# Rescheduling of the last tiles' top-k, attention, gathers and first residual add in the expert phase

A Trainium2 kernel in raw Bass, reviewed for correctness before it was run.

## The reference

~~~python
import numpy as np
import jax
import jax.numpy as jnp
def _softmax(x, axis=-1):
    return jax.nn.softmax(x, axis=axis)
def _gelu(x):
    return jax.nn.gelu(x, approximate=True)
def _silu(x):
    return jax.nn.silu(x)
def _sigmoid(x):
    return jax.nn.sigmoid(x)
def _layernorm(x, axis=-1, eps=1e-05):
    m = jnp.mean(x, axis=axis, keepdims=True)
    v = jnp.var(x, axis=axis, keepdims=True)
    return (x - m) / jnp.sqrt(v + eps)
def _scatter_add(tgt, idx, src, axis=0):
    return tgt.at[idx].add(src)
def _segment_sum(src, seg, n):
    return jax.ops.segment_sum(src, seg, n)
kernel_name = 'mk_prb_d1_jaxref_r8_b5fa3d'
def setup_inputs(seed: int=0):
    np.random.seed(seed)
    _w = jnp.asarray
    def _L0_attn_setup():
        import jax, jax.numpy as jnp
        import numpy as np
        import math
        D = 256
        K = 64
        NUM_HEADS = 32
        HEAD_DIM = K // NUM_HEADS
        SPARSITY = 0.1
        LN_EPS = 1e-05
        key = jax.random.key(seed)
        ks = jax.random.split(key, 12)
        B, S = (1, 128)
        sc = 0.02
        inp = {'x': jax.random.normal(ks[0], (B, S, D), dtype=jnp.float32), 'gamma': jnp.ones((D,), jnp.float32), 'beta': jnp.zeros((D,), jnp.float32), 'W1': jax.random.normal(ks[1], (128, D), jnp.float32) * sc, 'b1': jnp.zeros((128,), jnp.float32), 'W2': jax.random.normal(ks[2], (64, 128), jnp.float32) * sc, 'b2': jnp.zeros((64,), jnp.float32), 'W3': jax.random.normal(ks[3], (1, 64), jnp.float32) * sc, 'b3': jnp.zeros((1,), jnp.float32), 'Wqkv': jax.random.normal(ks[4], (3 * K, D), jnp.float32) * sc, 'bqkv': jnp.zeros((3 * K,), jnp.float32), 'Wout': jax.random.normal(ks[5], (D, K), jnp.float32) * sc, 'bout': jnp.zeros((D,), jnp.float32)}
        return inp
    _L0_attn_in = _L0_attn_setup()
    def _L0_ffn_setup():
        import jax, jax.numpy as jnp
        import numpy as np
        B, S, D = (4, 512, 256)
        E, K, I, J = (8, 2, 176, 704)
        CAP_FACTOR = 1.25
        STD = 0.02
        def _moe_routed(x_flat, router, w_up_gate, w_down):
            T, d = x_flat.shape
            logits = jnp.einsum('td,de->te', x_flat, router)
            topk_logits, sel = jax.lax.top_k(logits, K)
            cw = jax.nn.softmax(topk_logits, axis=-1).astype(x_flat.dtype)
            C = int(np.ceil(T * K / E * CAP_FACTOR))
            e_flat = sel.reshape(-1)
            oh = jax.nn.one_hot(e_flat, E, dtype=jnp.int32)
            pos_all = jnp.cumsum(oh, axis=0) - oh
            pos = jnp.take_along_axis(pos_all, e_flat[:, None], axis=1)[:, 0]
            valid = pos < C
            safe_pos = jnp.where(valid, pos, C)
            tok = jnp.repeat(jnp.arange(T), K)
            buf = jnp.zeros((E, C, d), x_flat.dtype).at[e_flat, safe_pos].set(x_flat[tok], mode='drop')
            gate_up = jnp.einsum('ecd,edm->ecm', buf, w_up_gate)
            gate, up = jnp.split(gate_up, [I], axis=-1)
            h = jax.nn.silu(gate) * up
            out_buf = jnp.einsum('eci,eid->ecd', h, w_down)
            gathered = out_buf[e_flat, jnp.minimum(safe_pos, C - 1)]
            gathered = gathered * valid[:, None].astype(x_flat.dtype)
            w = cw.reshape(-1)
            y = jnp.zeros((T, d), x_flat.dtype).at[tok].add(w[:, None] * gathered)
            return y
        def _shared_mlp(x_flat, shared_w_up_gate, shared_w_down):
            gu = jnp.einsum('td,dm->tm', x_flat, shared_w_up_gate)
            gate, up = jnp.split(gu, [J], axis=-1)
            return jnp.einsum('tm,md->td', jax.nn.silu(gate) * up, shared_w_down)
        key = jax.random.key(seed)
        kx, kr, ku, kd, ksu, ksd = jax.random.split(key, 6)
        x = jax.random.normal(kx, (B, S, D), dtype=jnp.float32)
        router = STD * jax.random.truncated_normal(kr, -3, 3, (D, E), dtype=jnp.float32)
        w_up_gate = STD * jax.random.truncated_normal(ku, -3, 3, (E, D, 2 * I), dtype=jnp.float32)
        w_down = STD * jax.random.truncated_normal(kd, -3, 3, (E, I, D), dtype=jnp.float32)
        shared_w_up_gate = STD * jax.random.truncated_normal(ksu, -3, 3, (D, 2 * J), dtype=jnp.float32)
        shared_w_down = STD * jax.random.truncated_normal(ksd, -3, 3, (J, D), dtype=jnp.float32)
        return {'x': x, 'router': router, 'w_up_gate': w_up_gate, 'w_down': w_down, 'shared_w_up_gate': shared_w_up_gate, 'shared_w_down': shared_w_down}
    _L0_ffn_in = _L0_ffn_setup()
    _d = {'L0_attn_x': _L0_attn_in['x'], 'L0_attn_gamma': _L0_attn_in['gamma'], 'L0_attn_beta': _L0_attn_in['beta'], 'L0_attn_W1': _L0_attn_in['W1'], 'L0_attn_b1': _L0_attn_in['b1'], 'L0_attn_W2': _L0_attn_in['W2'], 'L0_attn_b2': _L0_attn_in['b2'], 'L0_attn_W3': _L0_attn_in['W3'], 'L0_attn_b3': _L0_attn_in['b3'], 'L0_attn_Wqkv': _L0_attn_in['Wqkv'], 'L0_attn_bqkv': _L0_attn_in['bqkv'], 'L0_attn_Wout': _L0_attn_in['Wout'], 'L0_attn_bout': _L0_attn_in['bout'], 'L0_ffn_router': _L0_ffn_in['router'], 'L0_ffn_w_up_gate': _L0_ffn_in['w_up_gate'], 'L0_ffn_w_down': _L0_ffn_in['w_down'], 'L0_ffn_shared_w_up_gate': _L0_ffn_in['shared_w_up_gate'], 'L0_ffn_shared_w_down': _L0_ffn_in['shared_w_down']}
    _x0 = _d['L0_attn_x']
    _d['L0_attn_x'] = jax.random.normal(jax.random.fold_in(jax.random.key(seed), 1), (16, 256, 256), dtype=_x0.dtype)
    del _x0
    return _d
def reference(L0_attn_x, L0_attn_gamma, L0_attn_beta, L0_attn_W1, L0_attn_b1, L0_attn_W2, L0_attn_b2, L0_attn_W3, L0_attn_b3, L0_attn_Wqkv, L0_attn_bqkv, L0_attn_Wout, L0_attn_bout, L0_ffn_router, L0_ffn_w_up_gate, L0_ffn_w_down, L0_ffn_shared_w_up_gate, L0_ffn_shared_w_down):
    def _L0_attn_ref(x, gamma, beta, W1, b1, W2, b2, W3, b3, Wqkv, bqkv, Wout, bout):
        import jax, jax.numpy as jnp
        import numpy as np
        import math
        D = 256
        K = 64
        NUM_HEADS = 32
        HEAD_DIM = K // NUM_HEADS
        SPARSITY = 0.1
        LN_EPS = 1e-05
        B, S, d = x.shape
        mu = jnp.mean(x, -1, keepdims=True)
        var = jnp.var(x, -1, keepdims=True)
        xn = (x - mu) * jax.lax.rsqrt(var + LN_EPS) * gamma + beta
        h = jnp.einsum('bsd,fd->bsf', xn, W1)
        pair = jax.nn.relu(h[:, :, None, :] - h[:, None, :, :] + b1)
        pair = jax.nn.relu(jnp.einsum('bijf,gf->bijg', pair, W2) + b2)
        sim = jnp.einsum('bijg,og->bijo', pair, W3)[..., 0] + b3[0]
        diag = jnp.arange(S)
        sim = sim.at[:, diag, diag].set(0.0)
        k_sparse = max(1, int(S * SPARSITY))
        _, top_idx = jax.lax.top_k(sim, k_sparse)
        mask = jnp.full((B, S, S), -jnp.inf, dtype=x.dtype)
        bidx = jnp.arange(B)[:, None, None]
        iidx = jnp.arange(S)[None, :, None]
        mask = mask.at[bidx, iidx, top_idx].set(0.0)
        qkv = jnp.einsum('bsd,ed->bse', xn, Wqkv) + bqkv
        q, k, v = jnp.split(qkv, 3, axis=-1)
        def heads(t):
            return t.reshape(B, S, NUM_HEADS, HEAD_DIM).transpose(0, 2, 1, 3)
        q, k, v = (heads(q), heads(k), heads(v))
        scores = jnp.einsum('bhid,bhjd->bhij', q, k) / math.sqrt(HEAD_DIM)
        scores = scores + mask[:, None, :, :]
        attn = jax.nn.softmax(scores, axis=-1)
        ao = jnp.einsum('bhij,bhjd->bhid', attn, v)
        ao = ao.transpose(0, 2, 1, 3).reshape(B, S, K)
        out = jnp.einsum('bsk,dk->bsd', ao, Wout) + bout
        return x + out
    def _L0_ffn_ref(x, router, w_up_gate, w_down, shared_w_up_gate, shared_w_down):
        import jax, jax.numpy as jnp
        import numpy as np
        B, S, D = (4, 512, 256)
        E, K, I, J = (8, 2, 176, 704)
        CAP_FACTOR = 1.25
        STD = 0.02
        def _moe_routed(x_flat, router, w_up_gate, w_down):
            T, d = x_flat.shape
            logits = jnp.einsum('td,de->te', x_flat, router)
            topk_logits, sel = jax.lax.top_k(logits, K)
            cw = jax.nn.softmax(topk_logits, axis=-1).astype(x_flat.dtype)
            C = int(np.ceil(T * K / E * CAP_FACTOR))
            e_flat = sel.reshape(-1)
            oh = jax.nn.one_hot(e_flat, E, dtype=jnp.int32)
            pos_all = jnp.cumsum(oh, axis=0) - oh
            pos = jnp.take_along_axis(pos_all, e_flat[:, None], axis=1)[:, 0]
            valid = pos < C
            safe_pos = jnp.where(valid, pos, C)
            tok = jnp.repeat(jnp.arange(T), K)
            buf = jnp.zeros((E, C, d), x_flat.dtype).at[e_flat, safe_pos].set(x_flat[tok], mode='drop')
            gate_up = jnp.einsum('ecd,edm->ecm', buf, w_up_gate)
            gate, up = jnp.split(gate_up, [I], axis=-1)
            h = jax.nn.silu(gate) * up
            out_buf = jnp.einsum('eci,eid->ecd', h, w_down)
            gathered = out_buf[e_flat, jnp.minimum(safe_pos, C - 1)]
            gathered = gathered * valid[:, None].astype(x_flat.dtype)
            w = cw.reshape(-1)
            y = jnp.zeros((T, d), x_flat.dtype).at[tok].add(w[:, None] * gathered)
            return y
        def _shared_mlp(x_flat, shared_w_up_gate, shared_w_down):
            gu = jnp.einsum('td,dm->tm', x_flat, shared_w_up_gate)
            gate, up = jnp.split(gu, [J], axis=-1)
            return jnp.einsum('tm,md->td', jax.nn.silu(gate) * up, shared_w_down)
        b, s, d = x.shape
        x_flat = x.reshape(b * s, d)
        routed = _moe_routed(x_flat, router, w_up_gate, w_down)
        shared = _shared_mlp(x_flat, shared_w_up_gate, shared_w_down)
        return (routed + shared).reshape(b, s, d)
    x = L0_attn_x
    xn = _layernorm(x, axis=-1)
    x = x + _L0_attn_ref(xn, L0_attn_gamma, L0_attn_beta, L0_attn_W1, L0_attn_b1, L0_attn_W2, L0_attn_b2, L0_attn_W3, L0_attn_b3, L0_attn_Wqkv, L0_attn_bqkv, L0_attn_Wout, L0_attn_bout) + _L0_ffn_ref(xn, L0_ffn_router, L0_ffn_w_up_gate, L0_ffn_w_down, L0_ffn_shared_w_up_gate, L0_ffn_shared_w_down)
    return x
_drawn_inputs = setup_inputs
def setup_inputs(seed=0):
    import zlib
    import numpy as np
    out = dict(_drawn_inputs(seed))
    spreads = {'L0_attn_gamma': (1.0, 0.6),
     'L0_attn_beta': (0.0, 0.8),
     'L0_attn_b1': (0.0, 0.8),
     'L0_attn_b2': (0.0, 0.8),
     'L0_attn_bqkv': (0.0, 0.8),
     'L0_attn_bout': (0.0, 0.734)}
    factors = {'L0_attn_W1': 8.0,
     'L0_attn_W2': 8.0,
     'L0_attn_W3': 8.0,
     'L0_attn_Wqkv': 8.0,
     'L0_attn_Wout': 5.594,
     'L0_ffn_router': 8.0,
     'L0_ffn_w_up_gate': 8.0,
     'L0_ffn_w_down': 8.0,
     'L0_ffn_shared_w_up_gate': 4.22,
     'L0_ffn_shared_w_down': 4.214}
    for name, (base, spread) in spreads.items():
        noise = np.random.default_rng([zlib.crc32(name.encode()), seed]).standard_normal(out[name].shape)
        drawn = base * np.exp(spread * noise) if base else spread * noise
        out[name] = jnp.asarray(drawn.astype(out[name].dtype))
    for name, factor in factors.items():
        out[name] = (out[name] * factor).astype(out[name].dtype)
    return out
~~~

## The kernel before

This version passed the check below.

Parts that the change does not touch are left out, as marked.

~~~python
import concourse.bass as bass
from concourse import mybir
from contextlib import ExitStack
def lsn_attention_moe_block(
    nc: bass.Bass,
    x_d: bass.AP,
    gamma_d: bass.AP,
    beta_d: bass.AP,
    w1t_d: bass.AP,
    b1_d: bass.AP,
    w2t_d: bass.AP,
    b2_d: bass.AP,
    w3_d: bass.AP,
    b3_d: bass.AP,
    wqkvt_d: bass.AP,
    bqkv_d: bass.AP,
    woutt_d: bass.AP,
    bout_d: bass.AP,
    router_d: bass.AP,
    wug_d: bass.AP,
    wdn_d: bass.AP,
    swug_d: bass.AP,
    swdn_d: bass.AP,
    out_d: bass.AP,
):
# ... lines 26 to 28 left out
    ALU = mybir.AluOpType
    ACT = mybir.ActivationFunctionType
    AX = mybir.AxisListType.X
    ds = bass.ds
    P = 128
    NB, S, D = x_d.shape
    DC = D // P
    NT = NB * S // P
    HALVES = S // P
    F1, G2 = w2t_d.shape
    KD = woutt_d.shape[0]
    HEADS, HD = 32, KD // 32
    TOPK = max(1, int(S * 0.1))
    ROUNDS = (TOPK + 7) // 8
    EPS = 1e-5
    SCALE = float(HD) ** -0.5
    E = router_d.shape[1]
    TOKENS = NB * S
    CAP = -(-TOKENS * 2 * 5 // (E * 4))
    SLOTS = E * CAP
    I = wdn_d.shape[1]
    TAIL = 64
    IM = I - TAIL
    J = swdn_d.shape[0]
    JC = (J - TAIL) // P
    LOWEST = -3.0e38
    UNIT = 4
    STEP_ROWS = 2 * UNIT
    STEPS = P // STEP_ROWS
    BSTEPS = HALVES * STEPS
# ... lines 59 to 61 left out
    NPE = CAP // P
    GPE = NPE // 2
    GB = 2 * GPE
    CT = 4
    NCH = NT // CT
    BEHIND = 3
    XE = 4
    RING = 4
    AHEAD = 2
    x_t = x_d.rearrange("b (h p) d -> p (b h) d", p=P)
    out_t = out_d.rearrange("b (h p) d -> p (b h) d", p=P)
    kv_dram = nc.dram_tensor("kv_rows", (TOKENS, 2 * KD), f32, kind="Internal").ap()
    slot_dram = nc.dram_tensor("slot_inputs", (SLOTS, D), f32, kind="Internal").ap()
    xn_dram = nc.dram_tensor("xn_rows", (P, TOKENS // P, D), f32, kind="Internal").ap()
    yslot_dram = nc.dram_tensor("slot_outputs", (SLOTS, D), f32, kind="Internal").ap()
    ctx = ExitStack()
    with ctx:
        def sb(name, shape, dt=f32):
            return ctx.enter_context(nc.sbuf_tensor(name, shape, dt))
        def sem(name):
            return ctx.enter_context(nc.semaphore(name))
# ... lines 83 to 101 left out
        ARENA = 39584
# ... lines 103 to 129 left out
        attn_base = taken[0]
        kvg = part(2 * TOPK * 2 * KD, 2, TOPK)
        prod_at = taken[0]
        prod = part(TOPK * KD, TOPK)
        taken[0] = prod_at
        pve = part(TOPK * (KD + HEADS), TOPK)
        sc = part(TOPK * HEADS, TOPK)
        z1 = part(S)
        z_both = part(HALVES * S, HALVES)
# ... lines 139 to 142 left out
        KEPT = ARENA - NT * D
# ... lines 144 to 171 left out
        bqkv = part(3 * KD)
        assert taken[0] <= attn_base + TOPK * 2 * KD
        taken[0] = attn_base + TOPK * 2 * KD
        logits = part(NT * E, NT)
        best = part(NT * E, NT)
# ... lines 177 to 190 left out
        valid = part(NT * 2, NT)
        assert taken[0] <= attn_base + 2 * TOPK * 2 * KD
        taken[0] = 0
        xe = [part(2 * D, 2) for _ in range(XE)]
# ... lines 195 to 225 left out
        ps = ctx.enter_context(nc.psum_tensor("ps", [P, 8, 512], f32))
# ... lines 227 to 301 left out
        h_high = sem("h_high")
        h_low = sem("h_low")
        down_done = sem("down_done")
        down_copied = sem("down_copied")
        y_stored = [sem(f"y_stored{i}") for i in range(2)]
        pads_zeroed = sem("pads_zeroed")
        swug_loaded = sem("swug_loaded")
        swdn_loaded = sem("swdn_loaded")
        sgu_done = sem("sgu_done")
        ssilu_done = sem("ssilu_done")
        smul_done = sem("smul_done")
        shigh_done = sem("shigh_done")
        slow_done = sem("slow_done")
        shared_high = sem("shared_high")
        shared_split = sem("shared_split")
        xT_high = sem("xT_high")
        xT_low = sem("xT_low")
        aoT_high = sem("aoT_high")
        aoT_low = sem("aoT_low")
        aoT_done = sem("aoT_done")
        sdown_done = sem("sdown_done")
        ys_gathered = [[sem(f"ys_gathered{i}{half}") for half in ("front", "back")] for i in range(2)]
        resid_loaded = sem("resid_loaded")
        resid_ready = sem("resid_ready")
        prep_step = sem("prep_step")
        out_ready = sem("out_ready")
        down_taken = sem("down_taken")
        out_stored = [sem(f"out_stored{i}") for i in range(2)]
        START = 1
        started = [*ln_step, logits_ready, logits_saved, t1_ready, t2_ready, xT1s_ready, xn2T_ready, h_saved, qkv_ready, qkv_saved, kv_stored,
                   xT1_kept]
        FIRST_CONSTS, LATE_CONSTS = 16 * (5 + 2 * DC), 16 * 7
        LN = [3 * HALVES + 2, 3 * HALVES + 1]
        TS = 3 * ROUNDS - 1
        FOLDS = (12, 6, 3, 2, 1)
        SUBBED, PV_DONE = 4, 5
        AS = PV_DONE + len(FOLDS) + 2
        MADE = 11 + HALVES
        LAG = 3
        GATHER_AT = 9
        PREP = 2 * CT
        SM = JC + 1
        SLOTS_S = NCH * SM
        GROUPS = BSTEPS // 2
        COPY, MOVE = 17, 20
        def dve_rows(s):
            return (6, 7, 6, 3, 3, 7, 5, 4, 5, 2, 7, 6, 2, 2, 3, 6)[s % STEPS]
        passed = {name: sem(f"{name}_passed") for name in ("dve", "pe", "pool")}
        def wait_alone(eng, name, what, value):
            eng.wait_ge(what, value)
            eng.sem_inc(passed[name], 1)
        UG_HIGH = {GPE * e - 3: e for e in range(1, E)}
        UG_LOW = {GPE * e - 2: e for e in range(1, E)}
        DN_HIGH = {GPE * e: e for e in range(1, E)}
        DN_LOW = {GPE * e + 1: e for e in range(1, E)}
        ALL = GB * (E // 2)
        EXP_AT = 0
        SWUG_HIGH, SWUG_LOW = {29: 0, 31: 1}, {32: 0, 34: 1}
        SWDN_HIGH, SWDN_LOW = 34, 37
        EXP_GROUP = {5: NT - 4, 23: NT - 3}
        TOKENS_HIGH, TOKENS_LOW = 36, 38
        EXP_SLOT = {10: NT - 2, 33: NT - 1}
        def expert_gate_up(i):
            return [(wug[i], *(h[:, :, :] for h in wug_r[i]))]
        def expert_down(i):
            return [(wdn[i][rows, m, :], *(h[rows, m, :] for h in wdn_r[i])) for m, rows in enumerate((slice(0, IM), slice(TAIL, 2 * TAIL)))]
        def expert_activations(g):
            return [(rows, sge[g % 3][rows, m, :], *(h[rows, m, :] for h in hTe_r[g % BEHIND]))
                    for m, rows in enumerate((slice(0, IM), slice(TAIL, 2 * TAIL)))]
        def slot_rows(m):
            return slice(0, P) if m < JC else slice(KD, KD + TAIL)
        def ps_heads():
            return ps[0:KD, 3, :]
        def ps_out(n, tiles=1):
            return ps[:, 4 + n:4 + n + tiles, 0:D]
        block = ctx.enter_context(nc.Block())
        @block.sync
        def _(sp):
            def load_x(b):
                sp.dma_start(xn1[:, ds(b * HALVES, HALVES), :], x_t[:, ds(b * HALVES, HALVES), :]).then_inc(x_loaded, 16)
            def load_const(dst, src, done):
                sp.dma_start(dst, src).then_inc(done, 16)
            load_x(0)
            for s in started:
                sp.sem_inc(s, START)
            load_const(router[:, :, :], router_d.rearrange("(c p) f -> p c f", p=P), first_loaded)
            load_const(w1t[:, :, :], w1t_d.rearrange("(c p) f -> p c f", p=P), first_loaded)
            for c in range(DC):
                load_const(gamma[:, c:c + 1], gamma_d[c * P:(c + 1) * P].rearrange("(p o) -> p o", o=1), first_loaded)
            for c in range(DC):
                load_const(beta[:, c:c + 1], beta_d[c * P:(c + 1) * P].rearrange("(p o) -> p o", o=1), first_loaded)
            sp.wait_ge(x_loaded, 16)
            load_x(1)
            load_const(wqkvt[:, :, :], wqkvt_d.rearrange("(c p) f -> p c f", p=P), first_loaded)
            load_const(b1[:, :], b1_d.rearrange("(p o) -> p o", o=1), first_loaded)
            load_const(bqkv[:, :], bqkv_d.partition_broadcast(P), first_loaded)
            load_const(w2t[:, :], w2t_d, late_loaded)
            sp.wait_ge(x_loaded, 32)
            load_x(2)
            load_const(b2[0:G2, :], b2_d.rearrange("(p o) -> p o", o=1), late_loaded)
            load_const(b2[G2:2 * G2, :], b2_d.rearrange("(p o) -> p o", o=1), late_loaded)
            load_const(b3[:, :], b3_d.partition_broadcast(P), late_loaded)
            load_const(bout[:, :], bout_d.partition_broadcast(P), late_loaded)
            sp.wait_ge(made, 1)
            load_const(w3win[0:G2, 32:33], w3_d.rearrange("o g -> g o"), late_loaded)
            load_const(w3win[G2:2 * G2, 33:34], w3_d.rearrange("o g -> g o"), late_loaded)
            LOADS = 4
            sp.wait_ge(x_loaded, 48)
            load_x(3)
            sp.wait_ge(made, 2)
            zv = slot_dram.rearrange("(k p n) d -> p k (n d)", k=NB, p=P)
            def store_batch(b):
                sp.dma_start(zv[:, ds(b, 1), :].rearrange("p k n -> p (k n)"), zeros).then_inc(slots_zeroed, 16)
                sp.wait_ge(ln_step[0], START + (b + 1) * LN[0])
                sp.dma_start(xn_dram[:, ds(b * HALVES, HALVES), :], xn1[:, ds(b * HALVES, HALVES), :]).then_inc(xn_spilled, 16)
                sp.wait_ge(qkv_saved, START + b * 2 + 2)
                sp.dma_start(kv_dram[ds(b * S, S), :].rearrange("(h p) n -> p h n", p=P), kvs)\
                  .then_inc(kv_stored, 16)
            with sp.Fori(0, NB - LOADS) as b:
# ... lines 421 to 456 left out
            SPLIT = 4
            SWUG_LOAD = 5
            SWDN_LOAD = SWUG_LOAD + 2 * DC * SPLIT
            WIDTH = 2 * J // SPLIT
# ... lines 461 to 463 left out
            def load_shared_down(m):
                if m < JC:
                    sp.dma_start(swdn[:, m, :], swdn_d[m * P:(m + 1) * P, :]).then_inc(swdn_loaded, 16)
                else:
                    sp.dma_start(swdn[0:KD, JC, :], woutt_d).then_inc(swdn_loaded, 16)
                    sp.dma_start(swdn[KD:KD + TAIL, JC, :], swdn_d[JC * P:J, :]).then_inc(swdn_loaded, 16)
            for g in range(ALL):
                if g + XE < ALL:
                    sp.wait_ge(xt_done, g + 1)
                    load_slots(g + XE)
# ... lines 474 to 484 left out
                if g % GPE == BEHIND - 1 and 0 < g // GPE < E - 1:
                    sp.wait_ge(down_done, g - BEHIND + 1)
                    load_down(g // GPE + 1)
            def load_resid(c):
# ... lines 489 to 492 left out
            def store_output(c, b):
# ... lines 494 to 497 left out
                sp.dma_start(out_t[:, c * CT + 2 * b:c * CT + 2 * b + 2, :], fin[c % 2][:, 2 * b:2 * b + 2, :]).then_inc(out_stored[c % 2], 16)
            sp.wait_ge(xt_done, ALL)
            load_resid(0)
            for g in range(ALL - BEHIND, ALL):
                store_group(g)
            for c in range(NCH):
# ... lines 504 to 510 left out
        def _(pool):
# ... lines 512 to 517 left out
            nc.gpsimd.memset(off_diag[:, :, :], 1.0).then_inc(made, 1)
            pool.wait_ge(made, 7)
            nc.gpsimd.affine_select(out=ident[:, :], in_=ident[:, :], compare_op=ALU.not_equal, fill=1.0, base=0,
                                    pattern=[[-1, P]], channel_multiplier=1).then_inc(made, 1)
# ... lines 522 to 530 left out
            def inverse_root(b, r):
                pool.wait_ge(ln_step[r], START + b * LN[r] + (2 * HALVES + 1))
                nc.gpsimd.tensor_tensor(rstd[:, r, :], veps[:, r, :], neg_half, ALU.pow).then_inc(rstd_ready[r], 1)
            inverse_root(0, 0)
            with pool.Fori(0, NB - 1) as b:
                inverse_root(b + 1, 0)
                inverse_root(b, 1)
            inverse_root(NB - 1, 1)
            pool.wait_ge(kv_stored, START + 16 * NB)
            pool.wait_ge(slots_zeroed, 16 * NB)
            def pace(b, op):
                if op % EVERY == 0:
                    wait_alone(pool, "pool", l2_done, b * BSTEPS + (BSTEPS + GATHER_AT + op * BSTEPS // ROW))
            def scatter_batch(b, before=None):
                wait_alone(pool, "pool", staged, b * 32 + 32)
                for h in range(HALVES):
                    for k in range(2):
                        if before is not None:
                            pace(before, TOPK + 2 * h + k)
                        pool.indirect_dma_start(
                            out=slot_dram, out_offset=bass.IndirectOffsetOnAxis(ap=istage[:, 2 * h + k:2 * h + k + 1], axis=0),
                            in_=xstage[:, h, :], in_offset=None, bounds_check=SLOTS - 1, oob_is_err=False).then_inc(scattered, 16)
            held = {}
            def hold(what, count):
                if count > held.get(what.name, 0):
                    held[what.name] = count
                    wait_alone(pool, "pool", what, count)
            def gather_turn(t, r):
                if t == NT - 4:
                    return l2_done, NB * BSTEPS - BSTEPS + GATHER_AT + r * (BSTEPS - GATHER_AT) // TOPK
                if t == NT - 1 and r >= IN_GROUPS:
                    return sgu_done, 1 + (r - IN_GROUPS) // 2
                return gu_done, GATHER_GROUP[t] + r * 5 // 8
            def gather_tile(b, h, first, paced, rows=range(TOPK)):
                t = b * HALVES + h
                wait_alone(pool, "pool", idx_ready, t + 1)
                if not first:
                    wait_alone(pool, "pool", attn_step, (t - 2) * AS + PV_DONE)
                for r in rows:
                    if r and r < paced:
                        pace(b, h * (ROW - TOPK) + r)
                    if r >= paced and t >= NT - 4:
                        hold(*gather_turn(t, r))
                    pool.indirect_dma_start(
                        out=kvg[:, h, r, :], out_offset=None, in_=kv_dram,
                        in_offset=bass.IndirectOffsetOnAxis(ap=gidx[:, h, r:r + 1], axis=0)).then_inc(gathered[h], 16)
            def split_expert(parts, loaded, count, done):
                pool.wait_ge(loaded, count)
                for i, (raw, high, low) in enumerate(parts):
                    nc.gpsimd.tensor_copy(high, raw).then_inc(we_high[0], 1)
                    wait_alone(pool, "pool", we_high[0], done + (i + 1))
                    nc.gpsimd.tensor_tensor(low, raw, high.bitcast(f32), ALU.subtract).then_inc(we_low[0], 1)
                    wait_alone(pool, "pool", we_low[0], done + (i + 1))
            def zero_pads():
                pool.wait_ge(l2_done, NB * BSTEPS)
                for high, low in (*wdn_r, *hTe_r):
                    nc.gpsimd.memset(high[0:TAIL, 1, :].bitcast(f32), 0.0).then_inc(pads_zeroed, 1)
                    nc.gpsimd.memset(low[0:TAIL, 1, :].bitcast(f32), 0.0).then_inc(pads_zeroed, 1)
            def add_residual(c):
                pool.wait_ge(resid_loaded, (c + 1) * 32)
                if c >= 2:
                    pool.wait_ge(out_stored[c % 2], c // 2 * 32)
                nc.gpsimd.tensor_tensor(fin[c % 2], resid, xnb, ALU.add).then_inc(resid_ready, 1)
                pool.wait_ge(resid_ready, 2 * c + 1)
                nc.gpsimd.tensor_tensor(fin[c % 2], fin[c % 2], bout[:, :].unsqueeze(1).to_broadcast([P, CT, D]), ALU.add)\
                    .then_inc(resid_ready, 1)
            GATHER_GROUP = {NT - 3: 0, NT - 2: 16, NT - 1: 32}
            IN_GROUPS = 13
            EARLY = 5
            EVERY = 1
            ROW = HALVES * TOPK + 4
            for b in range(EARLY):
                scatter_batch(b)
            for h in range(HALVES):
                gather_tile(0, h, True, TOPK)
            with pool.Fori(1, NB - EARLY + 1) as b:
                gather_tile(b, 0, False, TOPK)
                scatter_batch(b + (EARLY - 1), b)
                gather_tile(b, 1, False, TOPK)
            with pool.Fori(NB - EARLY + 1, NB - 2) as b:
                for h in range(HALVES):
                    gather_tile(b, h, False, TOPK)
            gather_tile(NB - 2, 0, False, 0)
            wait_alone(pool, "pool", gathered[0], (NB - 1) * (16 * TOPK))
            split_expert(expert_gate_up(0), wug_loaded[0], 16, 0)
            split_expert(expert_down(0), wdn_loaded[0], 32, 1)
            zero_pads()
            gather_tile(NB - 2, 1, False, 0)
            gather_tile(NB - 1, 0, False, 0)
            gather_tile(NB - 1, 1, False, 0, range(IN_GROUPS + 7))
            add_residual(0)
            gather_tile(NB - 1, 1, False, 0, range(IN_GROUPS + 7, TOPK))
            def output_turn(c, i):
                if c == 0:
                    return 4 + i * 3 // 4
                return (10, 15, 20, 25, 30, 36, 42)[c - 1] + i * 5 // 8
            def gather_outputs(c):
                if c == 0:
                    pool.wait_ge(down_done, ALL)
                    pool.wait_ge(y_stored[0], 16 * ALL // 2)
                    pool.wait_ge(y_stored[1], 16 * ALL // 2)
                if c >= 2:
                    pool.wait_ge(prep_step, (c - 1) * PREP)
                for n in range(CT):
                    for k in range(2):
                        hold(sgu_done, output_turn(c, 2 * n + k))
                        pool.indirect_dma_start(
                            out=ys[c % 2][:, n, k, :], out_offset=None, in_=yslot_dram,
                            in_offset=bass.IndirectOffsetOnAxis(ap=slot_get[:, c * CT + n, k:k + 1], axis=0))\
                            .then_inc(ys_gathered[c % 2][n // 2], 16)
            for c in range(NCH):
                if c:
                    add_residual(c)
                gather_outputs(c)
        @block.tensor
        def _(pe):
            pe.wait_ge(made, MADE)
            def transpose_first(b):
                pe.wait_ge(ln_step[0], START + b * LN[0] + (LN[0] - 1))
                pe.wait_ge(xT1_kept, START + b)
                for h in range(HALVES):
                    for c in range(DC):
                        last = nc.tensor.transpose(ps_t1[:, c, h * P:(h + 1) * P], xn1s[:, h, c * P:(c + 1) * P], ident[:, :])
                last.then_inc(t1_ready, 1)
            def router_logits(b):
                pe.wait_ge(xT1s_ready, START + b + 1)
                pe.wait_ge(logits_saved, START + b)
                for h in range(HALVES):
                    for c in range(DC):
                        last = nc.tensor.matmul(ps_logit[:, h, :], xT1s[:, c, h * P:(h + 1) * P], router[:, c, :],
                                                start=(c == 0), stop=(c == DC - 1))
                last.then_inc(logits_ready, 1)
            def transpose_second(b):
                pe.wait_ge(ln_step[1], START + b * LN[1] + LN[1])
                pe.wait_ge(xn2T_ready, START + b * DC)
                for h in range(HALVES):
                    for c in range(DC):
                        last = nc.tensor.transpose(ps_t2[:, c, h * P:(h + 1) * P], xn2s[:, h, c * P:(c + 1) * P], ident[:, :])
                last.then_inc(t2_ready, 1)
            def project(b):
                pe.wait_ge(xn2T_ready, START + b * DC + DC)
                pe.wait_ge(h_saved, START + b * 2)
                for c in range(DC):
                    last = nc.tensor.matmul(ps_h, w1t[:, c, :], xn2T[:, c, :], start=(c == 0), stop=(c == DC - 1))
                last.then_inc(h_ready, 1)
                pe.wait_ge(qkv_saved, START + b * 2)
                for h in range(HALVES):
                    for c in range(DC):
                        last = nc.tensor.matmul(ps_qkv[:, h, 0:3 * KD], xn2T[:, c, h * P:(h + 1) * P], wqkvt[:, c, :],
                                                start=(c == 0), stop=(c == DC - 1))
                last.then_inc(qkv_ready, 1)
# ... lines 682 to 759 left out
            def down(g):
# ... lines 761 to 768 left out
                for n in range(2):
                    for m, rows in enumerate((slice(0, IM), slice(0, P))):
                        last = products(ps_down(g)[:, n, :], [h[rows, m, n * P:(n + 1) * P] for h in hTe_r[g % BEHIND]],
                                        [h[rows, m, :] for h in wdn_r[i % 2]], m == 0, m == 1)
                last.then_inc(down_done, 1)
            for g in range(AHEAD):
                transpose_slots(g)
            layer3(NB * BSTEPS, BSTEPS - L3_STEPS)
            for g in range(ALL):
                if g + AHEAD < ALL:
                    transpose_slots(g + AHEAD)
                gate_up(g)
# ... lines 781 to 786 left out
            def shared_gate_up(q):
# ... lines 788 to 792 left out
                if q < 2:
                    pe.wait_ge(mul_done, ALL - 1 + q)
                else:
                    pe.wait_ge(smul_done, q - 1)
# ... lines 797 to 805 left out
            def shared_down(q):
# ... lines 807 to 812 left out
                if q == 0:
                    pe.wait_ge(down_copied, ALL)
                if m == 0 and c:
                    pe.wait_ge(down_taken, 2 * c)
# ... lines 817 to 821 left out
            for q in range(SLOTS_S):
                shared_gate_up(q)
                if q < BEHIND:
                    down(ALL - BEHIND + q)
                if q >= BEHIND:
                    shared_down(q - BEHIND)
# ... lines 828 to 832 left out
        def _(act):
# ... lines 834 to 920 left out
            def tokens_high(c):
                if c >= 2:
                    act.wait_ge(sgu_done, (c - 1) * SM)
                if c == 1:
                    act.wait_ge(down_done, ALL)
                nc.scalar.activation(xT_r[c % 2][0][:, :, :], xT1[:, :, c * (CT * P):(c + 1) * (CT * P)], ACT.Copy).then_inc(xT_high, 1)
            def slots_high(g):
# ... lines 928 to 933 left out
            def copy_down(g):
                act.wait_ge(down_done, g + 1)
                if g >= 2:
                    act.wait_ge(y_stored[g % 2], g // 2 * 16)
# ... lines 938 to 949 left out
            for g in range(AHEAD):
                slots_high(g)
            for g in range(ALL):
                gate_silu(g)
                if g:
                    activations_high(g - 1)
                if g + AHEAD < ALL:
                    slots_high(g + AHEAD)
                if g >= BEHIND:
# ... lines 959 to 965 left out
                if g == SWDN_HIGH:
                    shared_down_high()
                if g in EXP_GROUP:
                    exp_scores(EXP_GROUP[g])
                if g == TOKENS_HIGH:
                    tokens_high(0)
            def slot_silu(q):
# ... lines 973 to 975 left out
                if q == 0:
                    act.wait_ge(h_low, ALL - 1)
                if q >= 2:
                    act.wait_ge(slow_done, q - 1)
# ... lines 980 to 987 left out
            for q in range(SLOTS_S):
# ... lines 989 to 992 left out
                else:
                    activations_high(ALL - 1)
                if m == JC:
                    heads_high(c)
                if q < BEHIND:
                    copy_down(ALL - BEHIND + q)
                if m == 3 and c + 1 < NCH:
                    tokens_high(c + 1)
# ... lines 1001 to 1004 left out
        def _(dve):
# ... lines 1006 to 1062 left out
            ROUTED = NT // 4
# ... lines 1064 to 1141 left out
            def topk_rows(t, h, b):
                dve.wait_ge(topk_step, t * TS + TS)
                nc.vector.tensor_scalar(gidx[:, h, :], idx8[:, :, :].rearrange("p r k -> p (r k)"), batch_row[:, ds(b, 1)], None, ALU.add)\
                    .then_inc(idx_ready, 1)
            def weigh(t, h, n, first=False):
                if not first:
                    dve.wait_ge(attn_step, t * AS)
                dve.wait_ge(gathered[h], n * (16 * TOPK))
                nc.vector.tensor_tensor(prod, kvg[:, h, :, 0:KD], qao[:, ds(t, 1), :].to_broadcast([P, TOPK, KD]), ALU.mult)\
                    .then_inc(attn_step, 1)
            def add_pairs(t):
# ... lines 1153 to 1159 left out
            def less_max(t):
                dve.wait_ge(attn_step, t * AS + 3)
                nc.vector.tensor_tensor(sc, sc, smax[:, :].unsqueeze(1).to_broadcast([P, TOPK, HEADS]), ALU.subtract)\
                    .then_inc(attn_step, 1)
            def times_values(t, h):
                dve.wait_ge(exp_ready, t + 1)
                nc.vector.tensor_tensor(pve[:, :, 0:KD].rearrange("p r (h d) -> p r h d", d=2),
                                        kvg[:, h, :, KD:2 * KD].rearrange("p r (h d) -> p r h d", d=2),
                                        pve[:, :, KD:KD + HEADS].unsqueeze(3).to_broadcast([P, TOPK, HEADS, 2]), ALU.mult)\
                    .then_inc(attn_step, 1)
            def fold(t, i):
                n = FOLDS[i]
                rows = TOPK - sum(FOLDS[:i])
                dve.wait_ge(attn_step, t * AS + (PV_DONE + i))
                nc.vector.tensor_tensor(pve[:, 0:n, :], pve[:, 0:n, :], pve[:, rows - n:rows, :], ALU.add).then_inc(attn_step, 1)
# ... lines 1175 to 1182 left out
            TAKE, TOP = 5, 6
# ... lines 1184 to 1213 left out
                                fold(summed, 1)
                            if late and s16 == 11:
                                fold(summed, 3)
                            if early and s16 == 13:
                                add_pairs(scored)
                            if early and s16 == 14:
                                find_max(scored)
                            if early and s16 == 15:
                                less_max(scored)
                        if k == 1:
                            if early and s16 == 12:
                                weigh(scored, scored_h, scored_n, done == 1)
                        if k == min(2, dve_rows(s) - 1):
                            if topk and 0 <= r < ROUNDS:
                                topk_find(found, h, r)
                            if late and s16 == 10:
                                fold(summed, 2)
                            if late and s16 == 11:
                                fold(summed, 4)
                        if k == min(3, dve_rows(s) - 1):
                            if late and s16 == 11:
                                invert(summed)
                        if k == min(4, dve_rows(s) - 1):
                            if late and s16 == 11:
                                scale(summed)
            pair_batch(0, 0, 0)
            pair_batch(1, 1, 1)
            for b in range(2, NB - 1):
                pair_batch(b, b % 2, 2)
            pair_batch(NB - 1, 1, 3)
            def split_low(parts, high_done, done, low_done):
                for i, (raw, high, low) in enumerate(parts):
                    dve.wait_ge(high_done, done + (i + 1))
                    nc.vector.tensor_tensor(low, raw, high.bitcast(f32), ALU.subtract).then_inc(low_done, 1)
            def tokens_low(c):
                dve.wait_ge(xT_high, c + 1)
                high, low = xT_r[c % 2]
                nc.vector.tensor_tensor(low[:, :, :], xT1[:, :, c * (CT * P):(c + 1) * (CT * P)], high[:, :, :].bitcast(f32), ALU.subtract)\
                    .then_inc(xT_low, 1)
            def slots_low(g):
                dve.wait_ge(xt_high, g + 1)
                x = xTe_r[g % (AHEAD + 1)]
                nc.vector.tensor_tensor(x[1][:, :, :], ps_xt(g), x[0][:, :, :].bitcast(f32), ALU.subtract).then_inc(xt_low, 1)
            def gate_times_up(g):
                dve.wait_ge(silu_done, g + 1)
                for (rows, h, high, low), up in zip(expert_activations(g), (ps_up(g), ps_tail(g)[TAIL:2 * TAIL])):
                    last = nc.vector.tensor_tensor(h, h, up, ALU.mult)
                last.then_inc(mul_done, 1)
            def activations_low(g):
                dve.wait_ge(h_high, g + 1)
                for rows, h, high, low in expert_activations(g):
                    last = nc.vector.tensor_tensor(low, h, high.bitcast(f32), ALU.subtract)
                last.then_inc(h_low, 1)
            def last_topk(t, *rounds):
                for r in rounds:
                    topk_max(t, t % 2, r, NB - 1)
                    topk_find(t, t % 2, r)
                    if r == ROUNDS - 1:
                        topk_rows(t, t % 2, NB - 1)
            TOPK_AT = {5: (NT - 2, 0), 12: (NT - 2, 1), 14: (NT - 2, 2), 15: (NT - 2, 3), 22: (NT - 1, 0), 29: (NT - 1, 1), 30: (NT - 1, 2, 3)}
            ATTENTION_AT = {g: (t, i) for t, groups in ((NT - 4, (0, 1, 2, 4, 7, 9, 10, 12)), (NT - 3, (17, 19, 20, 22, 24, 25, 27, 29)))
                            for i, g in enumerate(groups)}
            ATTENTION_SLOT = {q: (t, i) for t, slots in ((NT - 2, (0, 1, 6, 7, 12, 13, 18, 19)), (NT - 1, (24, 25, 30, 31, 36, 37, 42, 43)))
                              for i, q in enumerate(slots)}
            WEIGH_SLOT = {(NCH - 1) * SM + 3: (NCH - 2, (0, 1)), (NCH - 1) * SM + 4: (NCH - 2, (2, 3)), (NCH - 1) * SM + JC: (NCH - 1, (0, 1))}
            for c in range(NCH - 2):
                WEIGH_SLOT[c * SM + SM + 4] = (c, (0, 1))
                WEIGH_SLOT[c * SM + SM + JC] = (c, (2, 3))
            def last_attention(t, i):
                h = t % 2
                if i == 0:
                    weigh(t, h, t // 2 + 1)
                if i == 1:
                    add_pairs(t)
                if i == 2:
                    find_max(t)
                if i == 3:
                    less_max(t)
                if i == 4:
                    times_values(t, h)
                if i == 5:
                    fold(t, 0)
                if i == 6:
                    for f in (1, 2, 3):
                        fold(t, f)
                if i == 7:
                    fold(t, 4)
                    invert(t)
                    scale(t)
            for g in range(AHEAD):
                slots_low(g)
            take_sims(NB - 1)
            for g in range(ALL):
                gate_times_up(g)
                if g:
                    activations_low(g - 1)
                if g + AHEAD < ALL:
                    slots_low(g + AHEAD)
                if g in UG_LOW:
                    e = UG_LOW[g]
                    split_low(expert_gate_up(e % 2), we_high[e % 2], e // 2 * 3, we_low[e % 2])
                if g in DN_LOW:
                    e = DN_LOW[g]
                    split_low(expert_down(e % 2), we_high[e % 2], e // 2 * 3 + 1, we_low[e % 2])
                if g in SWUG_LOW:
                    k = SWUG_LOW[g]
                    split_low([(swug[:, k, :], *(h[:, k, :] for h in swug_r))], shared_high, k, shared_split)
                if g == SWDN_LOW:
                    split_low([(swdn, *(h[:, :, :] for h in swdn_r))], shared_high, DC, shared_split)
                if g in TOPK_AT:
                    last_topk(*TOPK_AT[g])
                if g in ATTENTION_AT:
                    last_attention(*ATTENTION_AT[g])
                if g == TOKENS_LOW:
                    tokens_low(0)
            def slot_times_up(q):
                m = q % SM
                rows, bank = slot_rows(m), 2 * (q % 2) + 1 if m < JC else 2
                dve.wait_ge(ssilu_done, q + 1)
                nc.vector.tensor_tensor(sgs[q % 2][rows], sgs[q % 2][rows], ps[rows, bank, :], ALU.mult).then_inc(smul_done, 1)
# ... lines 1334 to 1358 left out
            for q in range(SLOTS_S):
# ... lines 1360 to 1363 left out
                else:
                    activations_low(ALL - 1)
                if m == JC:
                    heads_low(c)
# ... lines 1368 to 1385 left out
_PRE = "L0_attn_"
_INS = [("L0_attn_x", False), ("L0_attn_gamma", False), ("L0_attn_beta", False), ("L0_attn_W1", True), ("L0_attn_b1", False),
        ("L0_attn_W2", True), ("L0_attn_b2", False), ("L0_attn_W3", False), ("L0_attn_b3", False), ("L0_attn_Wqkv", True),
        ("L0_attn_bqkv", False), ("L0_attn_Wout", True), ("L0_attn_bout", False), ("L0_ffn_router", False),
        ("L0_ffn_w_up_gate", False), ("L0_ffn_w_down", False), ("L0_ffn_shared_w_up_gate", False),
        ("L0_ffn_shared_w_down", False)]
_OUTS = [((16, 256, 256), "float32")]
def kernel(**inputs):
# ... lines 1394 to 1396 left out
    from concourse.bass_utils import run_bass_kernel_spmd as _run
    nc = _bacc.Bacc("TRN2", target_bir_lowering=False, num_devices=1)
    arrays, args = {}, []
    for name, transposed in _INS:
# ... lines 1401 to 1409 left out
        args.append(nc.dram_tensor(f"in_{name}_dram", a.shape, _mybir.dt.from_np(a.dtype), kind="ExternalInput").ap())
    for i, (shape, dtype) in enumerate(_OUTS):
        dt = _mybir.dt.from_np(_np.dtype(dtype))
        args.append(nc.dram_tensor(f"out_{i}_dram", shape, dt, kind="ExternalOutput").ap())
# ... lines 1414 to 1418 left out
~~~

## The change

The change spreads the leftover attention and top-k work of the last four token tiles differently over the 40 expert groups. Tile NT-1 starts its top-k earlier, and the attention steps of NT-4 and NT-3 move to later groups, with the exponential of NT-3 following its subtraction. GpSimd also issues the first residual add three gather rows sooner, so that the output preparation of chunk 0 finds it ready. An explicit wait on the last expert down-projection guards that add, because the gather rows in front of it no longer imply it.

~~~diff
--- before.py
+++ after.py
@@ -357,9 +357,9 @@
         ALL = GB * (E // 2)
         EXP_AT = 0
         SWUG_HIGH, SWUG_LOW = {29: 0, 31: 1}, {32: 0, 34: 1}
         SWDN_HIGH, SWDN_LOW = 34, 37
-        EXP_GROUP = {5: NT - 4, 23: NT - 3}
+        EXP_GROUP = {5: NT - 4, 25: NT - 3}
         TOKENS_HIGH, TOKENS_LOW = 36, 38
         EXP_SLOT = {10: NT - 2, 33: NT - 1}
         def expert_gate_up(i):
             return [(wug[i], *(h[:, :, :] for h in wug_r[i]))]
@@ -587,8 +587,10 @@
                     nc.gpsimd.memset(high[0:TAIL, 1, :].bitcast(f32), 0.0).then_inc(pads_zeroed, 1)
                     nc.gpsimd.memset(low[0:TAIL, 1, :].bitcast(f32), 0.0).then_inc(pads_zeroed, 1)
             def add_residual(c):
                 pool.wait_ge(resid_loaded, (c + 1) * 32)
+                if c == 0:
+                    pool.wait_ge(down_done, ALL)
                 if c >= 2:
                     pool.wait_ge(out_stored[c % 2], c // 2 * 32)
                 nc.gpsimd.tensor_tensor(fin[c % 2], resid, xnb, ALU.add).then_inc(resid_ready, 1)
                 pool.wait_ge(resid_ready, 2 * c + 1)
@@ -616,11 +618,11 @@
             split_expert(expert_down(0), wdn_loaded[0], 32, 1)
             zero_pads()
             gather_tile(NB - 2, 1, False, 0)
             gather_tile(NB - 1, 0, False, 0)
-            gather_tile(NB - 1, 1, False, 0, range(IN_GROUPS + 7))
+            gather_tile(NB - 1, 1, False, 0, range(IN_GROUPS + 4))
             add_residual(0)
-            gather_tile(NB - 1, 1, False, 0, range(IN_GROUPS + 7, TOPK))
+            gather_tile(NB - 1, 1, False, 0, range(IN_GROUPS + 4, TOPK))
             def output_turn(c, i):
                 if c == 0:
                     return 4 + i * 3 // 4
                 return (10, 15, 20, 25, 30, 36, 42)[c - 1] + i * 5 // 8
@@ -1269,10 +1271,10 @@
                     topk_max(t, t % 2, r, NB - 1)
                     topk_find(t, t % 2, r)
                     if r == ROUNDS - 1:
                         topk_rows(t, t % 2, NB - 1)
-            TOPK_AT = {5: (NT - 2, 0), 12: (NT - 2, 1), 14: (NT - 2, 2), 15: (NT - 2, 3), 22: (NT - 1, 0), 29: (NT - 1, 1), 30: (NT - 1, 2, 3)}
-            ATTENTION_AT = {g: (t, i) for t, groups in ((NT - 4, (0, 1, 2, 4, 7, 9, 10, 12)), (NT - 3, (17, 19, 20, 22, 24, 25, 27, 29)))
+            TOPK_AT = {5: (NT - 2, 0), 12: (NT - 2, 1), 14: (NT - 2, 2), 15: (NT - 2, 3), 17: (NT - 1, 0), 25: (NT - 1, 1), 30: (NT - 1, 2, 3)}
+            ATTENTION_AT = {g: (t, i) for t, groups in ((NT - 4, (0, 1, 2, 4, 9, 10, 12, 14)), (NT - 3, (19, 20, 22, 24, 27, 29, 35, 39)))
                             for i, g in enumerate(groups)}
             ATTENTION_SLOT = {q: (t, i) for t, slots in ((NT - 2, (0, 1, 6, 7, 12, 13, 18, 19)), (NT - 1, (24, 25, 30, 31, 36, 37, 42, 43)))
                               for i, q in enumerate(slots)}
             WEIGH_SLOT = {(NCH - 1) * SM + 3: (NCH - 2, (0, 1)), (NCH - 1) * SM + 4: (NCH - 2, (2, 3)), (NCH - 1) * SM + JC: (NCH - 1, (0, 1))}
~~~

## The check

The check is the build for the chip, then a run in the instruction-level simulator with its race detector on. The run must end, and the outputs must be finite and agree with the reference within bounds. The ways it can end:

A. it passes
B. a data race: two accesses to the same memory (SBUF, PSUM or DRAM) that nothing orders, a PSUM bank conflict among them
C. a semaphore race: a wait that different increments can meet, or an increment or clear that is not ordered with a wait and can change what the wait sees
D. deadlock or hang: instructions wait on each other for ever, whether the build finds the cycle, the simulator stops, or the run times out
E. NaN or inf turns up in an output or on the way
F. wrong values: finite, but they differ from the reference by more than the check allows
G. a read of memory that was never written or still holds another tile's data, or an access out of bounds
H. the build refuses the kernel: no space, an operand or instruction that the hardware rules do not allow, or a check of the builder such as low-precision accumulation
I. the chip stops the program with an error

## The review, before the run

Constants: NT=32, TOPK=25, ROUNDS=4, ALL=40, BEHIND=3, SM=6, AS=12, PV_DONE=5, IN_GROUPS=13.

**`fin[0]` written earlier by GpSimd (least trusted).** The layout of `fin` is not shown. It appears to reuse expert-phase space.
- Before, rows 0..19 of tile 31 came first. Row 19 holds `sgu_done` at 1+(19-13)//2 = 4. TensorE issues `shared_gate_up(3)` after `down(39)`, so the add was ordered behind every expert matmul.
- Now the last row before the add is 16, which holds only `sgu_done` >= 2. That does not cover `down(38)` or `down(39)`.
- The new `pool.wait_ge(down_done, ALL)` restores this. `down_done` rises once per group on TensorE, so 40 means `down(39)` is complete.
- `down(39)` consumes both halves of `hTe_r`. ScalarE and VectorE work up to `activations_high(39)` and `activations_low(39)` must therefore be finished, including the shared-weight splits at groups 29 to 37.
- The old wait additionally covered `slot_times_up(1)`, `slot_silu(1)` and the first attention step of NT-2, which precedes them. Those touch staging and attention buffers that stay in use afterwards, so `fin` cannot sit there.
- `resid` and `xnb` are still guarded by `resid_loaded` >= 32, behind `xt_done` >= 40 on the sync queue.

**Deadlock through the new wait.** `down(39)` is issued at q=2.
- It needs `smul_done` >= 1, the activations of group 39 and the earlier copies. None of these needs rows 17..24 of tile 31.
- VectorE first needs that tile in full at slot 24. Slot 0 needs tile 30, gathered earlier in GpSimd order.
- The stores for groups 37..39 on the sync queue do not wait for GpSimd.
- No cycle found.

**Gather counts.** `range(17)` and `range(17, 25)` still issue 25 gathers, or 400 increments. Rows 17..24 hold `sgu_done` at 3,3,4,4,5,5,6,6, so `gather_outputs(0)` still starts behind 6. Its own `down_done` and `y_stored` waits remain.

**Attention tables.**
- NT-4 runs at 0,1,2,4,9,10,12,14 and NT-3 at 19,20,22,24,27,29,35,39. The keys do not collide and each tile keeps its eight steps in order.
- NT-3's `weigh` at 19 follows NT-4's `scale` at 14, and `dve.wait_ge(attn_step, t * AS)` holds too. NT-2 starts at slot 0, after group 39.
- `prod` and `pve` share space. Each tile ends before the next writes `prod`, so the overlay is safe.

**Exponential.** NT-3 subtracts at group 24, ScalarE exponentiates at 25, and VectorE multiplies at 27 behind `exp_ready`. VectorE at group 24 needs ScalarE only through group 24, so the cross-wait resolves. NT-4's order is 4, 5, 9.

**`kvg` reuse.**
- Tile 30 overwrites half 0 after `attn_step` >= 28*12+5, which is reached at group 9. Its gathers start at `gu_done` 16.
- Tile 31 overwrites half 1 after 29*12+5, reached at group 27. Its gathers start at 32.
- `wait_alone(pool, "pool", attn_step, (t - 2) * AS + PV_DONE)` protects both even if timing shifts.

**Top-k.**
- NT-2 ends at group 15 with `topk_rows`. NT-1 starts at 17, so the shared `idx8` is not interleaved.
- Between the read at 15 and the overwrite, VectorE also passes `gate_times_up(16)`, ScalarE's `activations_high(16)` and `activations_low(16)`, which order them through `mul_done` and `h_high`.
- `topk_rows(31)` stays at 30. It writes `gidx` half 1 after `weigh(29)` at 19 saw tile 29's gathers complete. Any reuse of the top-k buffers after 30 sees no change.

**Final readers.** Tile 29's `scale` moves from 29 to 39. Its heads belong to chunk 7, whose last tile finishes at slot 43, so this is not the limiting tile.

**Semaphore identity.** `down_done` is incremented only by TensorE, in order. `attn_step` and `topk_step` keep their per-tile counts. No clear was added.

**Build, shapes and numerics.** No access pattern, allocation, dtype or arithmetic changes. `ALL` is defined before `add_residual` and `c` is a Python integer. Two consecutive waits in front of one GpSimd add already occur for c >= 2.

The remaining doubt is the hidden overlay of `fin[0]`.

A 92%, B 4%, C 0.5%, D 1.5%, E 0.3%, F 0.7%, G 0.4%, H 0.4%, I 0.2%

Forecast: A

## The result

The version passed the check. It also gave the right result on a Trainium2 chip.

## An earlier try

An earlier version of this change deadlocked:

~~~text
DeadlockException: Deadlock detected!
simulate(): machine quiescent with 19 timeline(s) still parked — deadlock:
  core 0 I-14614: parked on SemWait { wait: SyncWait { sync_type: semaphore, id: 161, ant_name: Some("mul_done"), wait_mode: sem_ge_imm, wait_value: Some(37), wait_reg: None }, receive_overhead_ns: 8 }
  core 0 I-14615: parked on DeviceAcquire { device: Engine { engine: Activation, component: WAIT_STAGE }, role: OTHER, parts: DeviceParts { mask: 65535, mode: 0 } }
  core 0 I-14617: parked on DeviceAcquire { device: Engine { engine: Activation, component: WAIT_STAGE }, role: OTHER, parts: DeviceParts { mask: 65535, mode: 0 } }
  core 0 I-20211: parked on SemWait { wait: SyncWait { sync_type: semaphore, id: 141, ant_name: Some("attn_step"), wait_mode: sem_ge_imm, wait_value: Some(357), wait_reg: None }, receive_overhead_ns: 7 }
  core 0 I-20213: parked on DeviceAcquire { device: Engine { engine: DVE, component: WAIT_STAGE }, role: OTHER, parts: DeviceParts { mask: 65535, mode: 0 } }
  core 0 I-20215: parked on DeviceAcquire { device: Engine { engine: DVE, component: WAIT_STAGE }, role: OTHER, parts: DeviceParts { mask: 65535, mode: 0 } }
[cut]
~~~

From that version to this one:

~~~diff
--- before.py
+++ after.py
@@ -582,18 +582,20 @@
                     nc.gpsimd.tensor_tensor(low, raw, high.bitcast(f32), ALU.subtract).then_inc(we_low[0], 1)
                     wait_alone(pool, "pool", we_low[0], done + (i + 1))
             def zero_pads():
                 pool.wait_ge(l2_done, NB * BSTEPS)
                 for high, low in (*wdn_r, *hTe_r):
                     nc.gpsimd.memset(high[0:TAIL, 1, :].bitcast(f32), 0.0).then_inc(pads_zeroed, 1)
                     nc.gpsimd.memset(low[0:TAIL, 1, :].bitcast(f32), 0.0).then_inc(pads_zeroed, 1)
             def add_residual(c):
                 pool.wait_ge(resid_loaded, (c + 1) * 32)
+                if c == 0:
+                    pool.wait_ge(down_done, ALL)
                 if c >= 2:
                     pool.wait_ge(out_stored[c % 2], c // 2 * 32)
                 nc.gpsimd.tensor_tensor(fin[c % 2], resid, xnb, ALU.add).then_inc(resid_ready, 1)
                 pool.wait_ge(resid_ready, 2 * c + 1)
                 nc.gpsimd.tensor_tensor(fin[c % 2], fin[c % 2], bout[:, :].unsqueeze(1).to_broadcast([P, CT, D]), ALU.add)\
                     .then_inc(resid_ready, 1)
             GATHER_GROUP = {NT - 3: 0, NT - 2: 16, NT - 1: 32}
             IN_GROUPS = 13
             EARLY = 5
@@ -611,21 +613,21 @@
                 for h in range(HALVES):
                     gather_tile(b, h, False, TOPK)
             gather_tile(NB - 2, 0, False, 0)
             wait_alone(pool, "pool", gathered[0], (NB - 1) * (16 * TOPK))
             split_expert(expert_gate_up(0), wug_loaded[0], 16, 0)
             split_expert(expert_down(0), wdn_loaded[0], 32, 1)
             zero_pads()
             gather_tile(NB - 2, 1, False, 0)
             gather_tile(NB - 1, 0, False, 0)
-            gather_tile(NB - 1, 1, False, 0, range(IN_GROUPS))
+            gather_tile(NB - 1, 1, False, 0, range(IN_GROUPS + 4))
             add_residual(0)
-            gather_tile(NB - 1, 1, False, 0, range(IN_GROUPS, TOPK))
+            gather_tile(NB - 1, 1, False, 0, range(IN_GROUPS + 4, TOPK))
             def output_turn(c, i):
                 if c == 0:
                     return 4 + i * 3 // 4
                 return (10, 15, 20, 25, 30, 36, 42)[c - 1] + i * 5 // 8
             def gather_outputs(c):
                 if c == 0:
                     pool.wait_ge(down_done, ALL)
                     pool.wait_ge(y_stored[0], 16 * ALL // 2)
                     pool.wait_ge(y_stored[1], 16 * ALL // 2)
@@ -1265,19 +1267,19 @@
                     last = nc.vector.tensor_tensor(low, h, high.bitcast(f32), ALU.subtract)
                 last.then_inc(h_low, 1)
             def last_topk(t, *rounds):
                 for r in rounds:
                     topk_max(t, t % 2, r, NB - 1)
                     topk_find(t, t % 2, r)
                     if r == ROUNDS - 1:
                         topk_rows(t, t % 2, NB - 1)
             TOPK_AT = {5: (NT - 2, 0), 12: (NT - 2, 1), 14: (NT - 2, 2), 15: (NT - 2, 3), 17: (NT - 1, 0), 25: (NT - 1, 1), 30: (NT - 1, 2, 3)}
-            ATTENTION_AT = {g: (t, i) for t, groups in ((NT - 4, (0, 1, 2, 4, 9, 10, 12, 14)), (NT - 3, (19, 20, 22, 24, 27, 29, 35, 35)))
+            ATTENTION_AT = {g: (t, i) for t, groups in ((NT - 4, (0, 1, 2, 4, 9, 10, 12, 14)), (NT - 3, (19, 20, 22, 24, 27, 29, 35, 39)))
                             for i, g in enumerate(groups)}
             ATTENTION_SLOT = {q: (t, i) for t, slots in ((NT - 2, (0, 1, 6, 7, 12, 13, 18, 19)), (NT - 1, (24, 25, 30, 31, 36, 37, 42, 43)))
                               for i, q in enumerate(slots)}
             WEIGH_SLOT = {(NCH - 1) * SM + 3: (NCH - 2, (0, 1)), (NCH - 1) * SM + 4: (NCH - 2, (2, 3)), (NCH - 1) * SM + JC: (NCH - 1, (0, 1))}
             for c in range(NCH - 2):
                 WEIGH_SLOT[c * SM + SM + 4] = (c, (0, 1))
                 WEIGH_SLOT[c * SM + SM + JC] = (c, (2, 3))
             def last_attention(t, i):
                 h = t % 2
~~~

## Which parts matter

Each of these was run through the same check:

- the change without its part at lines 361 to 361 (from `EXP_GROUP = {5: NT - 4, 23: NT - 3}`) of the kernel before: deadlocked ("DeadlockException: Deadlock detected! / simulate(): machine quiescent with 17 timeline(s) still parked — deadlock: /   core 0 I-14420: parked on SemWait { wait: SyncWait { sync_type: semaphore, id: 141, ant_name: Some("attn_step"), wait_mode: sem_ge_imm, wait_value: Some(352), wait_reg: None }, receive_overhead_ns: 8 }")
- the change without its part at lines 591 to 591 (from `if c >= 2:`) of the kernel before: failed with a data race ("RaceCondition: Single-core race (core 0) / WRITE(arena) without proper synchronization with prior op READ(hTe2_high_67) which is DVE instruction #3728, but this WRITE is only synchronized with DVE instructions through #3727. / Prior Instruction I-20250 : DVE TensorTensor wait:S[h_high]>=39 out=[dt.float32r@hTe2_low_68_set:[[512, 112], [1, 256]]] in=[dt.float32@xstage_set:[[512, 112], [1, 256]], dt.float32@hTe2_high_67_set:[[512, 112], [1, 256]]] op=AluOpType.subtract ")
- the change without its part at lines 620 to 622 (from `gather_tile(NB - 1, 1, False, 0, range(IN_GROUPS + 7))`) of the kernel before: passed the check

## Why

Five places carried the risk. Runs decide four of them.

**Position of the exponential of tile 29 (NT - 3).**
- Tile 29 starts at `attn_step` 29*12 = 348. `less_max(29)` brings it to 352, which is `SUBBED = 4`. VectorE now runs that step in group 24.
- With the old `EXP_GROUP` entry 23, the run stopped with a wait parked on `attn_step` 352. The body of `exp_scores` is left out, but 352 is that count.
- In code order, ScalarE calls `exp_scores` late in group 23, before `gate_silu(24)`. VectorE calls `gate_times_up(24)` first in group 24, behind `dve.wait_ge(silu_done, g + 1)`, that is 25. It reaches `less_max(29)` only later in the same group.
- So ScalarE waits for a subtraction that stands behind ScalarE's own next SiLU.
- With 25, `gate_silu(24)` comes before the wait and the cycle is gone. `times_values(29)` follows at group 27 behind `exp_ready`. Entry 24 was not run.

**Distinct keys in `ATTENTION_AT`.**
- The earlier try gave NT - 3 the groups `(19, 20, 22, 24, 27, 29, 35, 35)`. The comprehension `{g: (t, i) ...}` keeps only the last entry for key 35, so step 6, folds 1 to 3, was never emitted.
- After `fold(29, 0)` the count is 348 + 6 = 354. At group 35 VectorE went straight to `fold(29, 4)`, which waits for 348 + 9 = 357. The printed wait value is 357.
- The three missing increments were VectorE's own. ScalarE's wait for `mul_done` 37 follows from that, because only `gate_times_up(36)` reaches 37 and it comes after group 35 in VectorE's code.
- The groups `35, 39` restore step 6.

**`fin[0]` over expert buffers.**
- GpSimd's last gather row before the add is now row 16, held at `sgu_done` 1 + (16 - 13)//2 = 2.
- `shared_gate_up(1)` waits for `mul_done` 40, so that count covers VectorE through `gate_times_up(39)` and no further. `activations_low(38)` is the next VectorE call in group 39.
- Without the new wait, the race report names exactly this. A write into the arena is ordered only through DVE instruction #3727, while #3728 reads `hTe2_high_67` and waits for `h_high` 39. That is `activations_low(38)`, and 38 % 3 = 2.
- `pool.wait_ge(down_done, ALL)` puts the add after `down(39)`, and so after the reads that feed the last expert products.
- The report does not name the writer. The removed line points to the add of `add_residual(0)`.

**The gather split.**
- Putting back `IN_GROUPS + 7`, with everything else kept, passed. Row 19 then holds `sgu_done` 4, so the split at `IN_GROUPS + 4` is not needed for correctness. The split makes the new wait necessary.
- The new wait cannot close a cycle with the eight late rows. `down(39)` is issued at slot 2, and VectorE first needs tile 31 at slot 24.

**`kvg` reuse.** `wait_alone(pool, "pool", attn_step, (t - 2) * AS + PV_DONE)` needs 353 before tile 31 overwrites half 1. `times_values(29)` reaches 353 at group 27.

Not settled: no run isolates the new tables, for instance old tables with the new exponential group. Whether the earlier try would also have raced on `fin[0]` is not shown. It added after row 12 with no `down_done` wait, but it deadlocked first.

## On a chip

The version gave the right result on a Trainium2 chip; how many chip runs were made, and whether other DMA timings were met, is not shown. The Trainium skill's page "DMA: Bandwidth & Descriptors" says that only a semaphore's full count means the data has landed. `weigh` keeps to that for the gathers, because it waits for `n * (16 * TOPK)`.

## The review in hindsight

The forecast was right. The step that decided it was the count at row 16: `sgu_done` 2 "does not cover `down(38)` or `down(39)`", and the new `down_done` wait does. The run without that wait raced on a read in `activations_low(38)`, inside the gap the review had marked.

Two short checks also met faults that other runs showed. "The keys do not collide" is what the earlier try got wrong. The exponential order 24, 25, 27 is what fails with 23.

One argument was indirect. The review said that because the old wait also covered `slot_times_up(1)`, whose buffers stay in use, "`fin` cannot sit there". The layout is left out, so this was inference: the version before passed, so `fin[0]` cannot share bytes with buffers that were still used after its add. The race report places the overlap on `hTe2_high`, but it does not rule out other buffers; the pass shows that no unordered overlap was found in the simulated run. The review kept this as its remaining doubt, which was fair.

## What to carry to other kernels

When a write into reused space is moved earlier, work out what the nearest remaining wait covers on each engine, down to the last instruction, and order the write after every earlier access to that space which the wait leaves out. When a step moves to a later loop group, check whether its consumer on another engine must move too: a wait placed one group before its producer deadlocked here, because the producer stood behind that engine's next output. In schedules written as dictionaries, check that the keys are distinct, since a repeated key drops a step and its semaphore increments without a message.
